# A change to a kernel

A Trainium2 kernel in Tile for eight cores. Each change is traced through the code before it is run; then its result is given, and at the end why.

## The reference

~~~python
import numpy as np
import jax
import jax.numpy as jnp
def _softmax(x, axis=-1):
    return jax.nn.softmax(x, axis=axis)
def _gelu(x):
    return jax.nn.gelu(x, approximate=True)
def _silu(x):
    return jax.nn.silu(x)
def _sigmoid(x):
    return jax.nn.sigmoid(x)
def _layernorm(x, axis=-1, eps=1e-5):
    m = jnp.mean(x, axis=axis, keepdims=True)
    v = jnp.var(x, axis=axis, keepdims=True)
    return (x - m) / jnp.sqrt(v + eps)
def _scatter_add(tgt, idx, src, axis=0):
    return tgt.at[idx].add(src)
def _segment_sum(src, seg, n):
    return jax.ops.segment_sum(src, seg, n)
kernel_name = 'mk_conv_seq_d1_conv_nhwc256_79adce'
def setup_float32(seed: int = 0):
    np.random.seed(seed)
    _w = jnp.asarray
    def _rec_inputs():
        import jax
        import jax.numpy as jnp
        _gk = jax.random.key(0)
        x = -0.0002928 + 1 * jax.random.normal(jax.random.fold_in(_gk, 1), (4, 64, 64, 256), jnp.float32)
        return x
    x = _rec_inputs()
    def _L0_conv_setup():
        import jax, jax.numpy as jnp
        import numpy as np
        key = jax.random.key(0)
        ks = jax.random.split(key, 8)
        B, W, H, C = (4, 64, 64, 256)
        C2 = C // 2
        s = 0.05
        x = jax.random.normal(ks[0], (B, W, H, C), dtype=jnp.float32)
        Wq = jax.random.normal(ks[1], (C, C2), dtype=jnp.float32) * s
        bq = jax.random.normal(ks[2], (C2,), dtype=jnp.float32) * s
        Wk = jax.random.normal(ks[3], (C, C2), dtype=jnp.float32) * s
        bk = jax.random.normal(ks[4], (C2,), dtype=jnp.float32) * s
        Wv = jax.random.normal(ks[5], (C, C), dtype=jnp.float32) * s
        bv = jax.random.normal(ks[6], (C,), dtype=jnp.float32) * s
        gamma = jnp.array([0.5], dtype=jnp.float32)
        return {'x': x, 'Wq': Wq, 'bq': bq, 'Wk': Wk, 'bk': bk, 'Wv': Wv, 'bv': bv, 'gamma': gamma}
    _L0_conv_all = _L0_conv_setup()
    _L0_conv_in = {k: v for k, v in _L0_conv_all.items() if k in ('Wq', 'bq', 'Wk', 'bk', 'Wv', 'bv', 'gamma', )}
    del _L0_conv_all
    return {
        "x": x,
        "L0_conv_Wq": _L0_conv_in["Wq"],
        "L0_conv_bq": _L0_conv_in["bq"],
        "L0_conv_Wk": _L0_conv_in["Wk"],
        "L0_conv_bk": _L0_conv_in["bk"],
        "L0_conv_Wv": _L0_conv_in["Wv"],
        "L0_conv_bv": _L0_conv_in["bv"],
        "L0_conv_gamma": _L0_conv_in["gamma"],
    }
def reference_float32(x, L0_conv_Wq, L0_conv_bq, L0_conv_Wk, L0_conv_bk, L0_conv_Wv, L0_conv_bv, L0_conv_gamma):
    import jax
    import jax.numpy as jnp
    def _L0_conv_ref(x, Wq, bq, Wk, bk, Wv, bv, gamma):
        import jax, jax.numpy as jnp
        import numpy as np
        B, W, H, C = x.shape
        N = W * H
        q = jnp.einsum('bwhc,cd->bwhd', x, Wq) + bq
        k = jnp.einsum('bwhc,cd->bwhd', x, Wk) + bk
        v = jnp.einsum('bwhc,cd->bwhd', x, Wv) + bv
        pq = q.reshape(B, -1, N)
        pk = k.reshape(B, -1, N)
        pv = v.reshape(B, -1, N)
        energy = jnp.einsum('bcn,bcm->bnm', pq, pk)
        attention = jax.nn.softmax(energy, axis=-1)
        out = jnp.einsum('bcm,bnm->bcn', pv, attention)
        out = out.reshape(B, W, H, C)
        return gamma * out + x
    def _gn(v, G=32, eps=1e-5):
        B_, H_, W_, C_ = v.shape
        g = v.reshape(B_, H_, W_, G, C_ // G)
        m = jnp.mean(g, axis=(1, 2, 4), keepdims=True)
        s = jnp.var(g, axis=(1, 2, 4), keepdims=True)
        return ((g - m) / jnp.sqrt(s + eps)).reshape(v.shape)
    def _ln_c(v, eps=1e-6):
        m = jnp.mean(v, axis=-1, keepdims=True)
        s = jnp.var(v, axis=-1, keepdims=True)
        return (v - m) / jnp.sqrt(s + eps)
    def _ln_t(v, eps=1e-5):
        m = jnp.mean(v, axis=-1, keepdims=True)
        s = jnp.var(v, axis=-1, keepdims=True)
        return (v - m) / jnp.sqrt(s + eps)
    def _to_tokens(v):
        B_, H_, W_, C_ = v.shape
        return v.reshape(B_, H_ * W_, C_)
    def _from_tokens(t, like):
        return t.reshape(like.shape)
    x = _L0_conv_ref(x, L0_conv_Wq, L0_conv_bq, L0_conv_Wk, L0_conv_bk, L0_conv_Wv, L0_conv_bv, L0_conv_gamma)
    return x
def setup_inputs():
    return {k: jnp.asarray(v).astype(jnp.bfloat16) for k, v in setup_float32(0).items()}
def reference(**inputs):
    out = reference_float32(**{k: v.astype(jnp.float32) for k, v in inputs.items()})
    return jax.tree.map(lambda v: v.astype(jnp.bfloat16), out)
~~~

## The kernel

This version passes the check below.

~~~python
from concourse import bass, masks, mybir
from concourse import replica_groups as RG
from concourse.libnrt import PhysicalAddress
F32 = mybir.dt.float32
I32 = mybir.dt.int32
BF16 = mybir.dt.bfloat16
ACTF = mybir.ActivationFunctionType
ALU = mybir.AluOpType
AX = mybir.AxisListType
ET = mybir.EngineType
CHUNKS = [(0, 512), (512, 512), (1024, 512), (1536, 256), (1792, 256)]
NP = 14
R_MAX = 2.0**80
R_MIN = 2.0**-60
def input_shard_spec():
    return {"x": (("core_a", "core_b"), None, None, None)}
def _peer(arm, r):
    base = arm.logical - arm.logical % 8
    me = RG.logical_to_physical_core_id(arm.logical, arm.node_id_4)
    to = RG.logical_to_physical_core_id(base + r, arm.node_id_4)
    pa = PhysicalAddress.from_phys(to)
    mask = RG.get_dma_mask_from_physical(me, to)
    return dict(pid=pa.pnc, routing_id=arm.pa.rid, dma_engine_mask=mask)
def _n_engines(arm, src, dst):
    base = arm.logical - arm.logical % 8
    a = RG.logical_to_physical_core_id(base + src, arm.node_id_4)
    b = RG.logical_to_physical_core_id(base + dst, arm.node_id_4)
    return bin(RG.get_dma_mask_from_physical(a, b)).count("1")
def kernel(tc, ins, outs):
    nc = tc.nc
    x, out = ins["x"], outs[0]
    xf = x[:, :, :, :].flatten()
    nch = len(CHUNKS)
    h_v = nc.vector.partition_id() % 2
    h_a = nc.scalar.partition_id() % 2
    with (
        tc.sbuf_pool(name="const", bufs=1) as cp,
        tc.sbuf_pool(name="work", bufs=1) as wp,
        tc.psum_pool(name="ps", bufs=2) as pp,
    ):
        ones = cp.tile([128, 512], BF16, name="ones")
        nc.vector.memset(ones[:], 1.0)
        one1 = cp.tile([1, 1], F32, name="one1")
        nc.vector.memset(one1[:], 1.0)
        ident = cp.tile([128, 128], BF16, name="ident")
        masks.make_identity(nc, ident[:])
        xl = cp.tile([128, 2, 8, 256], BF16, name="xl")
        xsrc = xf.rearrange("(c g k j e) -> c g k j e", c=128, g=2, k=2, j=8)
        xr = cp.tile([128, 2, 2, 1024], BF16, name="xr")
        xrsrc = xf.rearrange("(c g a k e) -> c g a k e", c=128, g=2, a=2, k=2)
        wqk = cp.tile([128, 2, 256], BF16, name="wqk")
        wv = cp.tile([128, 2, 256], BF16, name="wv")
        bqk = cp.tile([128, 256], BF16, name="bqk")
        bvt = cp.tile([128, 2], BF16, name="bvt")
        gam = cp.tile([128, 1], BF16, name="gam")
        bvf = cp.tile([128, 2], F32, name="bvf")
        gamf = cp.tile([128, 1], F32, name="gamf")
        for arm in tc.SwitchCoreId([ET.SP], n=128):
            k = arm.logical % 2
            for g in range(2):
                for q in range(2):
                    nc.sync.dma_start(
                        out=xl[:, g, 4 * q : 4 * q + 4, :], in_=xsrc[:, g, k, 4 * q : 4 * q + 4, :]
                    )
            nc.sync.dma_start(out=wv[:], in_=ins["L0_conv_Wv"][:, :].rearrange("(k p) d -> p k d", p=128))
        nc.scalar.dma_start(out=wqk[:, :, 0:128], in_=ins["L0_conv_Wq"][:, :].rearrange("(k p) d -> p k d", p=128))
        nc.scalar.dma_start(out=wqk[:, :, 128:256], in_=ins["L0_conv_Wk"][:, :].rearrange("(k p) d -> p k d", p=128))
        nc.scalar.dma_start(out=bqk[:, 128:256], in_=ins["L0_conv_bk"][:].partition_broadcast(128))
        nc.gpsimd.dma_start(out=bqk[:, 0:128], in_=ins["L0_conv_bq"][:].partition_broadcast(128))
        nc.gpsimd.dma_start(
            out=bvt[:], in_=ins["L0_conv_bv"][:].rearrange("(k p) -> p k", p=128), allow_slow_non_contiguous=True
        )
        nc.gpsimd.dma_start(out=gam[:], in_=ins["L0_conv_gamma"][:].partition_broadcast(128))
        tl = cp.tile([1, 1], F32, name="tl")
        nc.scalar.activation(out=tl[:], in_=one1[:], func=ACTF.Exp)
        xT = cp.tile([128, 2, 2, 8, 128], BF16, name="xT")
        Q = cp.tile([128, 16, 128], BF16, name="Q")
        Ks = cp.tile([128, 128], BF16, name="Ks")
        Kall = cp.tile([128, 2, 2, 8, 128], BF16, name="Kall")
        Vq = [cp.tile([128, 2, 4, 2, 256], BF16, name=f"V{q}") for q in range(2)]
        units = [(ci, 0, 2) for ci in range(nch - 1)] + [(nch - 1, 0, 1), (nch - 1, 1, 1)]
        recv = [cp.tile([128, 8, gn, CHUNKS[ci][1]], BF16, name=f"recv{i}") for i, (ci, _, gn) in enumerate(units)]
        Kt = Kall[:, :, :, :, :].rearrange("c g h j d -> c (g h j) d")
        lim = cp.tile([128, 2, nch], F32, name="lim")
        flag = cp.tile([128, 16], BF16, name="flag")
        fall = cp.tile([128, 8, 16], BF16, name="fall")
        fint = cp.tile([128, 1], I32, name="fint")
        def vt(rho):
            h, j, e = rho // 16, rho % 16 // 2, rho % 2
            return Vq[j // 4][:, h, j % 4, e, :]
        Qf = Q[:].rearrange("c j d -> c (j d)")
        ov = ovs = out[:, :, :, :].rearrange("b w h c -> b (w h c)").rearrange(
            "b (c g a k n) -> c b k g a n", c=128, g=2, a=2, k=2
        )
        with tc.collective(
            replica_groups=[list(range(8))],
            shared_outs=[Kall[:], Vq[0][:], Vq[1][:], fall[:]] + [t[:] for t in recv],
            sems=5 + len(units),
        ) as cc, tc.manual_schedule(engines={ET.PE, ET.DVE, ET.Activation}):
            def ps_e(shape, dt=F32):
                return pp.tile(shape, dt, name="e", tag="e", bufs=2)
            def ps_a(shape, dt=F32):
                return pp.tile(shape, dt, name="a", tag="a", bufs=2)
            warm = ps_a([128, 512])
            for i in range(8):
                nc.tensor.matmul(warm[:], lhsT=ones[:, 0:128], rhs=ones[:], start=True, stop=True)
            def tr(q, g):
                first = q == 0 and g == 0
                ps = (ps_e if first else ps_a)([128, 2, 4, 128], BF16)
                for k in range(2):
                    for j in range(4):
                        nc.tensor.transpose(
                            out=ps[:, k, j, :], in_=xl[:, g, 4 * q + j, k * 128 : (k + 1) * 128], identity=ident[:]
                        )
                dst = xT[:, :, g, 4 * q : 4 * q + 4, :]
                if first:
                    nc.vector.tensor_copy(out=dst, in_=ps[:])
                else:
                    nc.scalar.copy(out=dst, in_=ps[:])
            bb = bqk[:].rearrange("c (a d) -> c a d", a=2)
            def proj(ps, g, js, c0, c1):
                for i, j in enumerate(js):
                    for k in range(2):
                        nc.tensor.matmul(
                            ps[:, i, :],
                            lhsT=xT[:, k, g, j, :],
                            rhs=wqk[:, k, c0:c1],
                            start=k == 0,
                            stop=k == 1,
                        )
            def kput(ps, g, j0, nj):
                nc.vector.tensor_tensor(
                    out=Kall[:, g, bass.ds(h_v, 1), j0 : j0 + nj, :].rearrange("c o j d -> c (o j) d"),
                    in0=ps,
                    in1=bb[:, 1:2, :].to_broadcast([128, nj, 128]),
                    op=ALU.add,
                )
            def qput(ps, g, q):
                i0 = g * 8 + 4 * q
                nc.vector.tensor_tensor(
                    out=Q[:, i0 : i0 + 4, :], in0=ps, in1=bb[:, 0:1, :].to_broadcast([128, 4, 128]), op=ALU.add
                )
            def qproj(g, q):
                ps = ps_a([128, 4, 128])
                proj(ps, g, range(4 * q, 4 * q + 4), 0, 128)
                qput(ps[:], g, q)
            def vproj(jp, e, dve=False):
                ps = ps_a([128, 2, 256])
                for jj in range(2):
                    for k in range(2):
                        nc.tensor.matmul(
                            ps[:, jj, :],
                            lhsT=wv[:, k, e * 128 : (e + 1) * 128],
                            rhs=xT[:, k, :, 2 * jp + jj, :],
                            start=k == 0,
                            stop=k == 1,
                        )
                jl = 2 * jp % 4
                dst = Vq[jp // 2][:, bass.ds(h_v if dve else h_a, 1), jl : jl + 2, e, :].rearrange(
                    "p o j c -> p (o j) c"
                )
                if dve:
                    nc.vector.tensor_scalar(
                        out=dst, in0=ps[:], scalar1=bvf[:, e : e + 1], scalar2=None, op0=ALU.add
                    )
                else:
                    nc.scalar.activation(out=dst, in_=ps[:], func=ACTF.Identity, bias=bvt[:, e : e + 1])
            def send_k(g):
                for arm in tc.SwitchCoreId([ET.Pool], n=128):
                    r = arm.logical % 8
                    cc.remote_dma(Kall[:, g, r % 2], Kall[:, g, r % 2], remote_sem=cc.sems[g], **_peer(arm, r ^ 1))
                    cc.wait_inc(cc.sems[g], _n_engines(arm, r ^ 1, r), acquire=[Kall[:, g, 1 - r % 2]])
            def send_v(q):
                for arm in tc.SwitchCoreId([ET.Pool], n=128):
                    r = arm.logical % 8
                    v = Vq[q]
                    cc.remote_dma(v[:, r % 2], v[:, r % 2], remote_sem=cc.sems[2 + q], **_peer(arm, r ^ 1))
                    if q:
                        for a in range(2):
                            nc.gpsimd.dma_start(out=xr[:, :, a, :], in_=xrsrc[:, :, a, r % 2, :])
                    cc.wait_inc(cc.sems[2 + q], _n_engines(arm, r ^ 1, r), acquire=[v[:, 1 - r % 2]])
            mx = wp.tile([128, 1], BF16, name="mx")
            m1 = wp.tile([1, 1], BF16, name="m1")
            nshift = cp.tile([128, 1], F32, name="nshift")
            tr(0, 0)
            tr(1, 0)
            ps = ps_e([128, 4, 256])
            proj(ps, 0, range(4), 0, 256)
            qput(ps[:, :, 0:128], 0, 0)
            nc.vector.tensor_tensor(out=Ks[:], in0=ps[:, 0, 128:256], in1=bb[:, 1, :], op=ALU.add)
            kput(ps[:, :, 128:256], 0, 0, 4)
            tr(0, 1)
            ps = ps_e([128, 4, 128])
            proj(ps, 0, range(4, 8), 128, 256)
            kput(ps[:], 0, 4, 4)
            send_k(0)
            tr(1, 1)
            pse = ps_a([128, 512])
            nc.tensor.matmul(pse[:], lhsT=Ks[:], rhs=Qf[:, 0:512], start=True, stop=True)
            nc.vector.reduce_max(out=mx[:], in_=pse[:], axis=AX.X)
            ps = ps_e([128, 8, 128])
            proj(ps[:, 0:4, :], 1, range(4), 128, 256)
            vproj(0, 0)
            proj(ps[:, 4:8, :], 1, range(4, 8), 128, 256)
            psm = ps_a([1, 128], BF16)
            nc.tensor.transpose(out=psm[:], in_=mx[:], identity=ident[:])
            nc.vector.reduce_max(out=m1[:], in_=psm[:], axis=AX.X)
            vproj(0, 1)
            psb = ps_a([128, 1])
            nc.tensor.matmul(psb[:], lhsT=ones[0:1, 0:128], rhs=m1[:], start=True, stop=True)
            nc.vector.tensor_scalar(out=nshift[:], in0=psb[:], scalar1=-1.0, scalar2=None, op0=ALU.mult)
            kput(ps[:], 1, 0, 8)
            send_k(1)
            nc.vector.tensor_copy(out=bvf[:], in_=bvt[:])
            nc.vector.tensor_copy(out=gamf[:], in_=gam[:])
            fill = [
                lambda: vproj(1, 0),
                lambda: (vproj(1, 1, True), send_v(0)),
                lambda: vproj(2, 0, True),
                lambda: vproj(2, 1, True),
                lambda: vproj(3, 0, True),
                lambda: (vproj(3, 1, True), send_v(1)),
                lambda: qproj(0, 1),
                lambda: qproj(1, 0),
                lambda: qproj(1, 1),
            ]
            steps = []
            for ci, (n0, w) in enumerate(CHUNKS):
                T = 1024 // w
                for t in range(0, 32, T):
                    steps.append((ci, n0, w, T, t))
            P, acc, acs, pair, rinv = {}, {}, {}, {}, {}
            sfin = {}
            todo = []
            def emit_e(i):
                ci, n0, w, T, t = steps[i]
                ps = ps_e([128, T, w])
                for u in range(T):
                    nc.tensor.matmul(ps[:, u, :], lhsT=Kt[:, t + u, :], rhs=Qf[:, n0 : n0 + w], start=True, stop=True)
                p = wp.tile([128, T, w], BF16, name="p", tag="p", bufs=NP)
                nc.scalar.activation(out=p[:], in_=ps[:], func=ACTF.Exp, bias=nshift[:, 0:1], scale=1.0)
                P[i] = p
                if t // T % 2:
                    todo.append((i + (4 if i < 12 else 0), i))
            def emit_adds(i):
                ci, n0, w, T, t = steps[i]
                j = t // T
                p = P[i]
                pr = wp.tile([128, T, w], BF16, name="pr", tag="pr", bufs=2)
                nc.vector.tensor_tensor(out=pr[:], in0=P[i - 1][:], in1=p[:], op=ALU.add)
                if j == 1:
                    pair[ci] = pr
                    return
                if j == 3:
                    acs[ci] = wp.tile([128, T, w], F32, name="acs", tag="acs", bufs=2)
                src = pair[ci] if j == 3 else acs[ci]
                nc.vector.tensor_tensor(out=acs[ci][:], in0=src[:], in1=pr[:], op=ALU.add)
                if t + T == 32:
                    cur, m = acs[ci], T
                    while m > 1:
                        m //= 2
                        nxt = wp.tile([128, m, w], BF16 if m == 1 else F32, name="fold", tag=f"fold{m}", bufs=2)
                        nc.vector.tensor_tensor(out=nxt[:], in0=cur[:, 0:m, :], in1=cur[:, m : 2 * m, :], op=ALU.add)
                        cur = nxt
                    sfin[i + 4] = (ci, cur, w)
            def emit_sum(ci, sb, w):
                ps = ps_e([128, w])
                nc.tensor.matmul(ps[:], lhsT=ones[:, 0:128], rhs=sb[:, 0, :], start=True, stop=True)
                s = wp.tile([128, w], F32, name="s", tag="s", bufs=2)
                nc.scalar.copy(out=s[:], in_=ps[:])
                r = wp.tile([128, w], F32, name="rinv", tag="rinv", bufs=2)
                nc.vector.reciprocal(out=r[:], in_=s[:])
                rinv[ci] = r
                nc.vector.tensor_reduce(out=lim[:, 0, ci : ci + 1], in_=r[:], axis=AX.X, op=ALU.max)
                nc.vector.tensor_reduce(out=lim[:, 1, ci : ci + 1], in_=r[:], axis=AX.X, op=ALU.min)
                if ci == nch - 1:
                    send_flag()
            def send_flag():
                ok = wp.tile([128, 2, nch], F32, name="ok")
                nc.vector.tensor_scalar(out=ok[:, 0, :], in0=lim[:, 0, :], scalar1=R_MAX, scalar2=None, op0=ALU.is_le)
                nc.vector.tensor_scalar(out=ok[:, 1, :], in0=lim[:, 1, :], scalar1=R_MIN, scalar2=None, op0=ALU.is_ge)
                okm = wp.tile([128, 1], F32, name="okm")
                nc.vector.tensor_reduce(out=okm[:], in_=ok[:], axis=AX.XY, op=ALU.min)
                nc.vector.tensor_scalar(
                    out=flag[:], in0=okm[:].to_broadcast([128, 16]), scalar1=0.5, scalar2=None, op0=ALU.is_lt
                )
                sem = cc.sems[4 + len(units)]
                cc.remote_dma_broadcast_einops(fall[:], flag[:], remote_sem=sem, repeat="R p f -> S p R f")
                cc.wait_inc(sem, 16, acquire=[fall[:]])
            def finish_unit(ui):
                ci, g0, gn = units[ui]
                n0, w = CHUNKS[ci]
                rc = recv[ui]
                o = wp.tile([128, gn, w], F32, name="o", tag="o", bufs=2)
                nc.vector.scalar_tensor_tensor(
                    out=o[:], in0=acc[ci, g0][:, g0 : g0 + gn, 0:w], scalar=gam[:, 0:1],
                    in1=rinv[ci][:].unsqueeze(1).to_broadcast([128, gn, w]),
                    op0=ALU.mult, op1=ALU.mult,
                )
                a0, nn = n0 // 1024, n0 % 1024
                nc.vector.tensor_tensor(
                    out=rc[:, 0], in0=o[:], in1=xr[:, g0 : g0 + gn, a0, nn : nn + w], op=ALU.add
                )
                final = ui == len(units) - 1
                for arm in tc.SwitchCoreId([ET.Pool, ET.SP] + ([ET.Activation] if final else []), n=128):
                    r = arm.logical % 8
                    if r != 0:
                        cc.remote_dma(rc[:, r], rc[:, 0], remote_sem=cc.sems[4 + ui], **_peer(arm, 0))
                    else:
                        cc.wait_inc(
                            cc.sems[4 + ui],
                            sum(_n_engines(arm, s, 0) for s in range(1, 8)),
                            acquire=[rc[:, 1:8]],
                        )
                        for g in range(gn):
                            for k in range(2):
                                eng = nc.scalar if final and k else nc.sync
                                eng.dma_start(
                                    out=ov[:, :, k, g0 + g, a0, nn : nn + w],
                                    in_=rc[:, :, g, :].rearrange("c (b k) n -> c b k n", k=2)[:, :, k, :],
                                )
            def av_mm(i, g):
                ci, n0, w, T, t = steps[i]
                for u in range(T):
                    nc.tensor.matmul(
                        acc[ci, g][:, g, 0:w],
                        lhsT=vt(t + u)[:, g * 128 : (g + 1) * 128],
                        rhs=P[i][:, u, :],
                        start=(t + u == 0),
                        stop=(t + u == 31),
                    )
            av = []
            for i, (ci, n0, w, T, t) in enumerate(steps):
                if ci < nch - 1:
                    av.append((i, (0, 1), ci if t + T == 32 else None))
            last = [i for i, s in enumerate(steps) if s[0] == nch - 1]
            for g in range(2):
                for i in last:
                    av.append((i, (g,), nch - 1 + g if i == last[-1] else None))
            def emit_av(a):
                i, gs, ui = av[a]
                ci, t = steps[i][0], steps[i][4]
                if t == 0 and gs[0] == 0:
                    acc[ci, 0] = acc[ci, 1] = ps_a([128, 2, 512])
                if t == 0 and gs[0] == 1:
                    acc[ci, 1] = ps_a([128, 2, 512])
                for g in gs:
                    av_mm(i, g)
                if ui is not None:
                    finish_unit(ui)
            n = len(steps)
            a = 0
            for i in range(n):
                emit_e(i)
                if i in sfin:
                    emit_sum(*sfin.pop(i))
                if i < len(fill):
                    fill[i]()
                while todo and todo[0][0] <= i:
                    emit_adds(todo.pop(0)[1])
                lag = 5 if i < 12 else 6 if i < 22 else 7 if i < 32 else 8 if i < 42 else 9
                if i - a >= lag:
                    emit_av(a)
                    a += 1
            left = a
            while a < len(av):
                if sfin and a - left >= 5:
                    emit_sum(*sfin.pop(min(sfin)))
                emit_av(a)
                a += 1
            fm = wp.tile([128, 1], F32, name="fm")
            nc.vector.tensor_reduce(out=fm[:], in_=fall[:], axis=AX.XY, op=ALU.max)
            nc.vector.tensor_copy(out=fint[:], in_=fm[:])
        redo = nc.values_load(fint[0:1, 0:1], min_val=0, max_val=1)
        with tc.If(redo > 0):
            every = nc.dram_tensor("every", [8, 128, 2, 2048], BF16)
            so = wp.tile([128, 2, 16, 128], BF16, name="so")
            Kf = Kall[:].rearrange("c g h j d -> c (g h j d)")
            xv = xr[:].rearrange("c g a (i d) -> c g (a i) d", d=128)
            with tc.For_i(0, 16, 1) as i:
                qd = wp.tile([128, 128], BF16, name="qd")
                nc.vector.tensor_copy(out=qd[:], in_=Q[:, bass.ds(i, 1), :].rearrange("c o d -> c (o d)"))
                mxs = wp.tile([128, 4], F32, name="mxs")
                sums = wp.tile([128, 4], F32, name="sums")
                nmax = wp.tile([128, 1], F32, name="nmax")
                tot = wp.tile([128, 1], F32, name="tot")
                pn = wp.tile([128, 4, 1024], BF16, name="pn")
                def energies(k):
                    ps = pp.tile([128, 2, 512], F32, name="e", tag="e", bufs=2)
                    for u in range(2):
                        m0 = k * 1024 + u * 512
                        nc.tensor.matmul(ps[:, u, :], lhsT=qd[:], rhs=Kf[:, m0 : m0 + 512], start=True, stop=True)
                    return ps
                for k in range(4):
                    nc.vector.tensor_reduce(out=mxs[:, k : k + 1], in_=energies(k)[:], axis=AX.XY, op=ALU.max)
                nc.vector.tensor_reduce(out=tot[:], in_=mxs[:], axis=AX.X, op=ALU.max)
                nc.vector.tensor_scalar(out=nmax[:], in0=tot[:], scalar1=-1.0, scalar2=None, op0=ALU.mult)
                for k in range(4):
                    nc.scalar.activation(
                        out=pn[:, k, :], in_=energies(k)[:].rearrange("p u m -> p (u m)"), func=ACTF.Exp,
                        bias=nmax[:, 0:1], scale=1.0, accum_out=sums[:, k : k + 1],
                    )
                rs = wp.tile([128, 1], F32, name="rs")
                nc.vector.tensor_reduce(out=tot[:], in_=sums[:], axis=AX.X, op=ALU.add)
                nc.vector.reciprocal(out=rs[:], in_=tot[:])
                for k in range(4):
                    nc.vector.tensor_scalar(
                        out=pn[:, k, :], in0=pn[:, k, :], scalar1=rs[:, 0:1], scalar2=None, op0=ALU.mult
                    )
                av = pp.tile([128, 2, 512], F32, name="a", tag="a", bufs=2)
                for k in range(4):
                    tp = pp.tile([128, 8, 128], BF16, name="e", tag="e", bufs=2)
                    for u in range(8):
                        nc.tensor.transpose(out=tp[:, u, :], in_=pn[:, k, u * 128 : (u + 1) * 128], identity=ident[:])
                    pt = wp.tile([128, 8, 128], BF16, name="pt", tag="pt", bufs=2)
                    nc.scalar.copy(out=pt[:], in_=tp[:])
                    for u in range(8):
                        rho = 8 * k + u
                        for g in range(2):
                            nc.tensor.matmul(
                                av[:, g, 0:128],
                                lhsT=vt(rho)[:, g * 128 : (g + 1) * 128],
                                rhs=pt[:, u, :],
                                start=rho == 0,
                                stop=rho == 31,
                            )
                ag = wp.tile([128, 2, 128], F32, name="ag")
                nc.vector.tensor_scalar(
                    out=ag[:], in0=av[:, :, 0:128], scalar1=gamf[:, 0:1], scalar2=None, op0=ALU.mult
                )
                nc.vector.tensor_tensor(
                    out=so[:, :, bass.ds(i, 1), :].rearrange("c g o d -> c g (o d)"),
                    in0=ag[:],
                    in1=xv[:, :, bass.ds(i, 1), :].rearrange("c g o d -> c g (o d)"),
                    op=ALU.add,
                )
            sf = so[:].rearrange("c g i d -> c g (i d)")
            with tc.collective(replica_groups=[list(range(8))], shared_outs=[every[:]], sems=1) as c2:
                inc = c2.remote_dma_broadcast_einops(
                    every[:], sf, remote_sem=c2.sems[0], repeat="R c g n -> S R c g n"
                )
                print("inc", inc)
                c2.wait_inc(c2.sems[0], 16, acquire=[every[:]])
            ea = every[:].rearrange("r c g (a n) -> r c g a n", a=2)
            for r in range(8):
                for g in range(2):
                    nc.sync.dma_start(
                        out=ovs[:, r // 2, r % 2, g, :, :], in_=ea[r, :, g, :, :]
                    )
~~~

## The check

Each version is built for the chip and then run in the instruction-level simulator with its race detector on. The run must end, and the outputs must be finite and agree with the reference within bounds. A version can fail by a data race, a semaphore race, a deadlock, NaN or inf, wrong values, a read of memory that it has not written, or a refusal by the build. The simulator fills memory that was never written with NaN and refuses most reads of bytes that still belong to an earlier tile. Tile gives a tile its slot at its first write; tiles of one tag take their slots in the order in which the code first writes them, while other ready work may be reordered; a deadlock over slots is found when the kernel is built. The race detector takes semaphore waits and drains, with what follows from them, as order. Queue order serves between TensorE's matmuls and transposes, except in the row-tile case below; on another engine it does not order a compute instruction's write after an earlier compute instruction's read, whatever the distance. It also counts as data races, when nothing orders them, two engines on one PSUM bank and 32-partition quadrant, reads included; two matmuls from different row tiles of one tiling mode into one bank and quadrant; and two Pool instructions in which different Q7 cores both read or both write the same 16 partitions, the cores being counted from each operand's start partition. A wait on an engine's compute instruction covers its earlier compute instructions. Most reads of SBUF or PSUM bytes last written under another tensor's name are refused, padding included.

## Change 1, to the kernel above

~~~diff
--- before.py
+++ after.py
@@ -208,7 +208,7 @@
             vproj(0, 1)
             psb = ps_a([128, 1])
             nc.tensor.matmul(psb[:], lhsT=ones[0:1, 0:128], rhs=m1[:], start=True, stop=True)
-            nc.vector.tensor_scalar(out=nshift[:], in0=psb[:], scalar1=-1.0, scalar2=None, op0=ALU.mult)
+            nc.vector.tensor_scalar(out=nshift[:], in0=psb[:], scalar1=-1.0, scalar2=200.0, op0=ALU.mult, op1=ALU.add)
             kput(ps[:], 1, 0, 8)
             send_k(1)
             nc.vector.tensor_copy(out=bvf[:], in_=bvt[:])
~~~

### Trace

1. The diff has one hunk. The VectorE `tensor_scalar` writing `nshift` [128, 1] F32 from `psb` (PSUM, tag "a") gains a second immediate and a second op: `-m` becomes `-m + 200`. No semaphore, tag, shape or index changes. The consumer is `bias=nshift[:, 0:1]` in `emit_e`.

2. Is the new form legal? It has one PSUM input, two immediates and an fp32 SBUF output. An instruction immediate is fp32 on the Vector engine, so 200.0 is exact. `psb` is written by the matmul immediately before. Legality, space and ordering match the old instruction: same tiles, same engine, same neighbours `vproj(0, 1)` and `kput`.

3. What is `m`? `pse` holds energies of 128 sampled keys (`Ks`) against 512 queries. `reduce_max` gives 128 row maxima, the transpose and the second `reduce_max` give one maximum, and the ones matmul broadcasts it to 128 partitions. Elements of q have std near 0.05 * sqrt(256) = 0.8. An energy sums 128 products of std 0.64, so its std is near 7.2. The sample maximum over 65536 values is then roughly 30 to 40.

4. First trip, i = 0: steps[0] = (0, 0, 512, 2, 0). The activation computes exp(e - m + 200). For the sampled peak e is about m, so the argument is about 200, while fp32 exp overflows near 88.7. For a low energy of -40 with m = 35, the argument is 125, still above 88.7. Practically every element of `p` [128, 2, 512] is therefore +inf. bf16 has the fp32 exponent range and cannot rescue it. The middle and last trips (i = 40, w = 256 among them) use the same bias and the same energy distribution, so the result is the same.

5. Does the fallback notice? `pr`, `acs` and the folds add inf to inf, giving inf. `emit_sum` multiplies by ones, giving inf, and the reciprocal gives 0. `lim[:, 0]` = 0 passes `is_le R_MAX`; `lim[:, 1]` = 0 fails `is_ge R_MIN` = 2^-60. `ok` holds a 0, `okm` = 0, and `flag` = (0 < 0.5) = 1. Were the reciprocal NaN instead, an ordinary comparison would also come out false. `fall` receives ones from all eight cores, `fint` = 1, and every core enters `tc.If(redo > 0)` alike.

6. Would the fallback give correct values? It recomputes from `Q`, `Kall`, `Vq`, `xr` and `gamf`, none of which depends on `nshift`. `nmax` is a true per-query maximum, so its exponents are at most 0. For i = 0, 7 and 15 it covers Q tiles 0, 7 and 15; `energies(k)` spans columns 1024k to 1024k + 1023, and `rho = 8 * k + u` runs 0 to 31 in the same order that `Kt` and `vt(t + u)` use. `so` is filled for all 16 indices, then broadcast into `every`, and `ovs[:, r // 2, r % 2, g, :, :]` overwrites the whole output for r = 0..7. The `every` exchange waits for 16 before its reads. The final output would plausibly be finite and right.

7. What lies in between? `av_mm` multiplies V of mixed signs by inf rows: +inf and -inf meet in one PSUM sum, which is NaN. `finish_unit` forms `acc * gam * rinv`, which is NaN whatever rinv is. `rc[:, 0]` takes NaN, cores 1 to 7 send it to core 0, and core 0 stores NaN in `out` before the fallback overwrites it. The first non-finite value appears much earlier, at the very first Exp of `emit_e(0)`, on every core and every schedule.

8. Are those transient values harmless? The fallback repairs the final tensor, but the check lists NaN or inf as a failure in itself, and the simulator marks never-written memory with NaN, so a non-finite value met by an instruction is likely reported. The printed lines do not show whether finiteness is tested on intermediates. The other reading is a deliberate exercise of the fallback that ends correct.

9. Could another fault come sooner? The wait structure is unchanged, and before `emit_e(0)` only `nshift` differs. The fallback section, now executed, adds a loop and a second collective, but these come after the overflow.

10. Weighing: overflow at the first Exp is certain arithmetically; the fallback would likely restore the output if the run were allowed to reach it. The forecast is a failure on inf or NaN on the way, with a pass through the redo branch as the main alternative.

Verdict before the run: it produces NaN or inf (chance of passing: 33 in 100).

### Result

The version produced NaN or inf.

~~~text
concourse.bass_interp.WorkerFailure: Worker process crashed during simulation: 1 (exit code 1), 2 (exit code 1), 5 (exit code 1), 6 (exit code 1), 7 (exit code 1), 8 (exit code 1)
Worker 1 raised bass_rust.NonfiniteError: dt.float32@e_1424_set:[[1024, 128], [1, 1024]]_acted has 131072 nonfinite elements, 100%
(The other workers' errors are in this exception's `raised`, and on stderr.)
~~~

## Why change 1 failed

Another version passed the same check. Against the failing version (the hunks that bear on the fault; 6 others are left out):

~~~diff
--- before.py
+++ after.py
@@ -208,7 +211,9 @@
             vproj(0, 1)
             psb = ps_a([128, 1])
             nc.tensor.matmul(psb[:], lhsT=ones[0:1, 0:128], rhs=m1[:], start=True, stop=True)
-            nc.vector.tensor_scalar(out=nshift[:], in0=psb[:], scalar1=-1.0, scalar2=200.0, op0=ALU.mult, op1=ALU.add)
+            nc.vector.tensor_scalar(out=sh[:], in0=psb[:], scalar1=-2.0, scalar2=80.0, op0=ALU.mult, op1=ALU.add)
+            nc.vector.tensor_scalar(out=nshift[:], in0=psb[:], scalar1=-1.0, scalar2=16.0, op0=ALU.mult, op1=ALU.add)
+            nc.vector.tensor_tensor(out=nshift[:], in0=nshift[:], in1=sh[:], op=ALU.min)
             kput(ps[:], 1, 0, 8)
             send_k(1)
             nc.vector.tensor_copy(out=bvf[:], in_=bvt[:])
~~~

The changed line `scalar1=-1.0, scalar2=200.0, op0=ALU.mult, op1=ALU.add` makes `nshift` = 200 − m, where m is the largest sampled energy. `emit_e` then computes exp(e − m + 200). fp32 exp overflows near 88.7, so the result is finite only if e lies more than about 111 below m. With an energy spread near 7.2 and m likely near 30 to 40, no element does.

All 128 × 1024 = 131072 results are infinite, the "100%" of the message. Its [128, 1024] shape fits every `emit_e` tile (T·w = 1024), so the first, `emit_e(0)`, is likely the one named. The deciding rule comes from the message: the simulator refuses a nonfinite activation result at once, before any fallback.

The repair forms min(16 − m, 80 − 2m). For m = 35 that is −19, so the sampled peak becomes exp(16). This cures the overflow. The passing kernel at the start used −m, with a peak near exp(0).

By the code, infinite sums give reciprocal 0, which fails `is_ge` against `R_MIN`. `redo` is then 1, and the branch recomputes everything with its own `nmax` and overwrites the output (not run). By that reading the redo branch would replace the bad values if the run were allowed to reach it; the simulator stops before that, and no chip run is shown.

On a chip. Only the checker objects to this; by the code and the pages no harm to the result on a chip follows (not run).

The trace in hindsight. The forecast was right, by the right cause. Step 4 decided it: arguments of about 200 at the peak and 125 for −40 − 35 + 200, both above 88.7. Steps 5 and 6 followed the fallback soundly. One detail in step 4 is false: "i = 40, w = 256 among them". Three chunks of width 512 take 16 steps each, so w = 256 begins at i = 48, and i = 40 has w = 512. The overflow is the same there. Step 8 rested on a guess, whether intermediates are tested for finiteness; the message settles that they are. The correctness of the redo branch under this shift remains not run.

To carry over. When a change adds a constant to a softmax shift, add it to the largest and smallest likely energies and compare with the fp32 exp limit near 88.7. A fallback that recomputes the output later does not satisfy a simulator that refuses nonfinite intermediates.
